# A change to a kernel

A Trainium2 kernel in raw Bass. Each change is traced through the code before it is run; then its result is given, and at the end why.

## The inputs

From the reference program:

~~~python
kernel_name = 'mk_cond_resid_d1_seqx_r2_73e926'
_drawn_inputs = setup_inputs
def setup_inputs(seed: int=0):
    np.random.seed(seed)
    _w = jnp.asarray
    def _rec_inputs():
        import jax
        import jax.numpy as jnp
        _rk = jax.random.key(seed)
        x = 0.0001044 + 1 * jax.random.normal(jax.random.fold_in(_rk, 1), (16, 512, 512), jnp.float32)
        _lenS = 512 - jax.random.randint(jax.random.fold_in(_rk, 7), (16,), 0, max(1, 512 // 4) + 1, jnp.int32)
        _lenS2 = 512 - jax.random.randint(jax.random.fold_in(_rk, 8), (16,), 0, max(1, 512 // 4) + 1, jnp.int32)
        cond_1024 = 0.00141218 + 0.997886 * jax.random.normal(jax.random.fold_in(_rk, 11), (16, 512), jnp.float32)
        return (x, cond_1024)
    x, cond_1024 = _rec_inputs()
    def _L0_cond_setup():
        import jax, jax.numpy as jnp
        import numpy as np
        B, T, C = (64, 256, 512)
        key = jax.random.key(seed)
        ks = jax.random.split(key, 17)
        s_in = 1.0 / np.sqrt(C)
        def lin(kw, kb, fan_in):
            s = 1.0 / np.sqrt(fan_in)
            W = jax.random.uniform(kw, (C, fan_in), jnp.float32, -s, s)
            b = jax.random.uniform(kb, (C,), jnp.float32, -s, s)
            return (W, b)
        Wxz, bxz = lin(ks[0], ks[1], C)
        Whz, bhz = lin(ks[2], ks[3], C)
        Wxr, bxr = lin(ks[4], ks[5], C)
        Whr, bhr = lin(ks[6], ks[7], C)
        Wxh, bxh = lin(ks[8], ks[9], C)
        Whh, bhh = lin(ks[10], ks[11], C)
        Whq, bhq = lin(ks[12], ks[13], C)
        X = jax.random.normal(ks[14], (B, T, C), jnp.float32)
        h0 = jax.random.normal(ks[15], (B, C), jnp.float32)
        return {'X': X, 'h0': h0, 'Wxz': Wxz, 'bxz': bxz, 'Whz': Whz, 'bhz': bhz, 'Wxr': Wxr, 'bxr': bxr, 'Whr': Whr, 'bhr': bhr, 'Wxh': Wxh, 'bxh': bxh, 'Whh': Whh, 'bhh': bhh, 'Whq': Whq, 'bhq': bhq}
    _L0_cond_all = _L0_cond_setup()
    _L0_cond_in = {k: v for k, v in _L0_cond_all.items() if k in ('Wxz', 'bxz', 'Whz', 'bhz', 'Wxr', 'bxr', 'Whr', 'bhr', 'Wxh', 'bxh', 'Whh', 'bhh', 'Whq', 'bhq')}
    del _L0_cond_all
    return {'x': x, 'cond_1024': cond_1024, 'L0_cond_Wxz': _L0_cond_in['Wxz'], 'L0_cond_bxz': _L0_cond_in['bxz'], 'L0_cond_Whz': _L0_cond_in['Whz'], 'L0_cond_bhz': _L0_cond_in['bhz'], 'L0_cond_Wxr': _L0_cond_in['Wxr'], 'L0_cond_bxr': _L0_cond_in['bxr'], 'L0_cond_Whr': _L0_cond_in['Whr'], 'L0_cond_bhr': _L0_cond_in['bhr'], 'L0_cond_Wxh': _L0_cond_in['Wxh'], 'L0_cond_bxh': _L0_cond_in['bxh'], 'L0_cond_Whh': _L0_cond_in['Whh'], 'L0_cond_bhh': _L0_cond_in['bhh'], 'L0_cond_Whq': _L0_cond_in['Whq'], 'L0_cond_bhq': _L0_cond_in['bhq']}
def setup_inputs(seed=0):
    import zlib
    import numpy as np
    out = dict(_drawn_inputs(seed))
    spreads = {}
    factors = {'cond_1024': 3.353,
     'L0_cond_bxz': 22.801,
     'L0_cond_Whz': 4.098,
     'L0_cond_bhz': 24.378,
     'L0_cond_Wxr': 8.0,
     'L0_cond_bxr': 200.0,
     'L0_cond_Whr': 8.0,
     'L0_cond_bhr': 200.0,
     'L0_cond_bxh': 4.701,
     'L0_cond_bhh': 4.614}
    for name, (base, spread) in spreads.items():
        noise = np.random.default_rng([zlib.crc32(name.encode()), seed]).standard_normal(out[name].shape)
        drawn = base * np.exp(spread * noise) if base else spread * noise
        out[name] = jnp.asarray(drawn.astype(out[name].dtype))
    for name, factor in factors.items():
        out[name] = (out[name] * factor).astype(out[name].dtype)
    return out
~~~

## The kernel

This version passes the check below. Lines that stand in the diff are not repeated here, as marked.

~~~python
from contextlib import ExitStack
import concourse.bass as bass
from concourse import mybir
F32 = mybir.dt.float32
ALU = mybir.AluOpType
ACT = mybir.ActivationFunctionType
P = 128
G = 4
Q = 32
B = 16
C = G * P
R, Z, H = range(3)
PARTS = [(0, 1), (1, 2), (2, 4)]
N = len(PARTS)
def gru(nc, x_t, x_res, h0, w_x, w_h, w_q, b_gate, b_out, out):
# ... lines 16 to 40 stand in the diff
        pre_t = [sb(f"pre_t{g}", [P, G, Q]) for g in range(3)]
        r_gate = sb("r_gate", [P, G, B])
        z_gate = sb("z_gate", [P, G, B])
        z_not = sb("z_not", [P, G, B])
# ... lines 45 to 58 stand in the diff
        bias_loaded = sem("bias_loaded")
# ... lines 60 to 66 stand in the diff
        xr_used = sem("xr_used")
        s1_ready = sem("s1_ready")
        s2_ready = sem("s2_ready")
        s4_ready = sem("s4_ready")
        s3_ready = sem("s3_ready")
        xb_loaded = sem("xb_loaded")
        xb_used = sem("xb_used")
        p1_done = sem("p1_done")
        p56_done = sem("p56_done")
# ... lines 76 to 85 stand in the diff
        stored = [sem("stored0"), sem("stored1")]
        pre_done = [sem("r_pre_done"), sem("z_pre_done"), sem("h_pre_done")]
        r_turned = [sem(f"r_turned{h}") for h in range(N)]
        z_turned = sem("z_turned")
        h_turned = [sem(f"h_turned{h}") for h in range(N)]
        r_ready = [sem(f"r_ready{h}") for h in range(N)]
        z_ready = sem("z_ready")
        cand_ready = [sem(f"cand_ready{h}") for h in range(N)]
        reset_ready = [sem(f"reset_ready{h}") for h in range(N)]
# ... lines 95 to 104 stand in the diff
        def turn_loop(eng, turn):
            turn(0, first=True, last=False)
            with eng.Fori(1, turns - 1) as i:
                turn(i, first=False, last=False)
            turn(turns - 1, first=False, last=True)
        @block.sync
        def _(sp):
# ... lines 112 to 202 stand in the diff
                if first and c == 0:
                    pe.wait_ge(wh_loaded[g], 16)
                for m in range(G):
                    for h, (a, _) in enumerate(PARTS):
                        if m == a and g == R:
                            pe.wait_ge(state_ready[h], t + 1)
                        if m == a and g == H:
                            pe.wait_ge(reset_ready[h], t + 1)
                    if g == H:
                        of = reset_state[:, m, B:2 * B] if s == 0 else reset_state[:, m, :]
                    else:
# ... lines 214 to 338 stand in the diff
                        act.wait_ge(r_turned[h], t + 1)
                        nc.scalar.activation(r_gate[:, a:b], pre_t[R][:, a:b, mine], ACT.Sigmoid
                                             ).then_inc(r_ready[h], 1)
# ... lines 342 to 388 stand in the diff
                nc.vector.tensor_tensor(fresh[:, a:b], z_not[:, a:b], cand[:, a:b], ALU.mult
                                        ).then_inc(fresh_ready[h], 1)
            def renew(t, h, new):
                a, b = PARTS[h]
                dve.wait_ge(fresh_ready[h], t + 1)
                nc.vector.tensor_tensor(new[:, a:b], fresh[:, a:b], kept[:, a:b], ALU.add
                                        ).then_inc(state_ready[h], 1)
            def turn(i, first, last):
                for c in range(4):
# ... lines 398 to 409 stand in the diff
                    for h, (a, b) in enumerate(PARTS):
                        dve.wait_ge(r_ready[h], t + 1)
                        nc.vector.tensor_tensor(reset_state[:, a:b, B:2 * B], r_gate[:, a:b], old[:, a:b], ALU.mult
# ... lines 413 to 420 stand in the diff
                    for h in range(N):
                        turn_pre(H, par, PARTS[h], h_turned[h])
                    take_fresh(t, 0)
                    take_fresh(t, 1)
                    renew(t, 0, new)
                    take_fresh(t, 2)
                    renew(t, 1, new)
                    renew(t, 2, new)
# ... lines 429 to 443 stand in the diff
            turn_loop(dve, turn)
            add_y(pairs - 1, 1, turns)
_W = "L0_cond_"
def kernel(**inputs):
    import numpy as _np
    import concourse.bacc as _bacc
    from concourse import mybir as _mybir
    from concourse.bass_utils import run_bass_kernel_spmd as _run
    x = _np.asarray(inputs["x"])
    batch, steps, chans = x.shape
    pairs = steps // 2
    def by_block(v):
        return v.reshape(*v.shape[:-1], G, Q, G).swapaxes(-1, -2).reshape(v.shape)
    def weight(name, blocked):
        w = _np.asarray(inputs[_W + name]).T.reshape(P, G, C)
# ... lines 459 to 477 stand in the diff
    for name, v in data.items():
        v = _np.ascontiguousarray(v)
# ... lines 480 to 486 stand in the diff
    return _np.ascontiguousarray(y.transpose(3, 0, 2, 1, 4)).reshape(batch, steps, chans)
~~~

## The check

Each version is built for the chip and then run in the instruction-level simulator with its race detector on. The run must end, and the outputs must be finite and agree with the reference within bounds. A version can fail by a data race, a semaphore race, a deadlock, NaN or inf, wrong values, a read of memory that it has not written, or a refusal by the build. The simulator fills memory that was never written with NaN and refuses most reads of bytes that still belong to an earlier tile. The race detector takes semaphore waits and drains, with what follows from them, as order. Queue order serves between TensorE's matmuls and transposes, except in the row-tile case below; on another engine it does not order a compute instruction's write after an earlier compute instruction's read, whatever the distance. It also counts as data races, when nothing orders them, two engines on one PSUM bank and 32-partition quadrant, reads included; two matmuls from different row tiles of one tiling mode into one bank and quadrant; and two Pool instructions in which different Q7 cores both read or both write the same 16 partitions, the cores being counted from each operand's start partition. A wait on an engine's compute instruction covers its earlier compute instructions. Most reads of SBUF or PSUM bytes last written under another tensor's name are refused, padding included.

## Change 1, to the kernel above

~~~diff
--- before.py
+++ after.py
@@ -16,25 +16,27 @@
     turns = x_t.shape[0]
     pairs = 2 * turns
     half = G // 2
+    W = P + P // 2
+    CW = G * W
     with ExitStack() as ctx:
         def sb(name, shape):
             return ctx.enter_context(nc.sbuf_tensor(name, shape, F32))
-        def bank(name):
-            return ctx.enter_context(nc.psum_tensor(name, [P, 512], F32))
+        def bank(name, banks=1):
+            return ctx.enter_context(nc.psum_tensor(name, [P, 512 * banks], F32))
         def sem(name):
             return ctx.enter_context(nc.semaphore(name))
-        wx = [sb(f"wx{g}", [P, G, C]) for g in range(3)]
+        wx = [sb(f"wx_{n}", [P, G, CW]) for n in "vu"]
         wh = [sb(f"wh{g}", [P, G, C]) for g in range(3)]
         wq = sb("wq", [P, G, C])
-        w_sum = [sb(f"t{n}", [P, half, C]) for n in range(1, 5)]
-        bias_in = sb("bias_in", [P, 2, 3, P])
-        bias_rows = sb("bias_rows", [P, 3, P])
+        w_sum = [sb(f"t{n}", [P, half, CW]) for n in range(1, 5)]
+        bias_in = sb("bias_in", [P, 2, 2, W])
+        bias_rows = sb("bias_rows", [P, 2, W])
         bias_out = sb("bias_out", [P, P])
         xr = sb("xr", [P, 2, G, Q])
-        x_b = sb("x_b", [P, G, Q])
+        x_b1 = sb("x_b1", [P, half, Q])
         x_sum = {n: sb(f"s{n}", [P, half, Q]) for n in range(1, 5)}
-        p16 = sb("p16", [P, P])
-        p167 = sb("p167", [P, P])
+        p16 = sb("p16", [P, W])
+        p167 = sb("p167", [P, W])
         y_io = sb("y_io", [P, 2, P])
         states = sb("states", [P, 2, G, 3 * B])
         reset_state = sb("reset_state", [P, G, 2 * B])
@@ -45,14 +47,13 @@
         cand = sb("cand", [P, G, B])
         kept = sb("kept", [P, G, B])
         fresh = sb("fresh", [P, G, B])
-        rh_bank = [bank(f"rh_bank{a}") for a in range(2)]
-        z_bank = [bank(f"z_bank{a}") for a in range(2)]
+        gates = [bank(f"gates{a}", 2) for a in range(2)]
         y_bank = bank("y_bank")
         p16_bank = bank("p16_bank")
         p5_bank = bank("p5_bank")
         p7_bank = bank("p7_bank")
         zeroed = sem("zeroed")
-        wx_loaded = [sem(f"wx_loaded{g}") for g in range(3)]
+        wx_loaded = [sem("wv_loaded"), sem("wu_loaded")]
         wh_loaded = [sem(f"wh_loaded{g}") for g in range(3)]
         wq_loaded = sem("wq_loaded")
         t_ready = [sem(f"t{n}_ready") for n in range(1, 5)]
@@ -60,7 +61,7 @@
         bias_ready = sem("bias_ready")
         h0_loaded = sem("h0_loaded")
         banks_primed = sem("banks_primed")
-        r_filled = sem("r_filled")
+        u_filled = sem("u_filled")
         p5_filled = sem("p5_filled")
         y_filled = sem("y_filled")
         xr_loaded = sem("xr_loaded")
@@ -76,10 +77,10 @@
         p7_done = sem("p7_done")
         p16_copied = sem("p16_copied")
         p167_ready = sem("p167_ready")
-        za_put = sem("za_put")
-        ha_put = sem("ha_put")
-        zb_put = sem("zb_put")
-        hb_put = sem("hb_put")
+        va_put = sem("va_put")
+        ua_put = sem("ua_put")
+        vb_put = sem("vb_put")
+        ub_put = sem("ub_put")
         y_loaded = [sem("y_loaded0"), sem("y_loaded1")]
         y_projected = sem("y_projected")
         y_added = sem("y_added")
@@ -95,10 +96,23 @@
         fresh_ready = [sem(f"fresh_ready{h}") for h in range(N)]
         state_ready = [sem(f"state_ready{h}") for h in range(N)]
         block = ctx.enter_context(nc.Block())
+        Z_AT = 512 - P
+        R_AT = (512, 512 + W)
+        H_AT = 512 + P // 2
         def flat(t):
             return t.rearrange("p m b -> p (m b)")
-        def gate_bank(g, par):
-            return z_bank[par][:, 0:P] if g == Z else rh_bank[par][:, (0 if g == R else P):(P if g == R else 2 * P)]
+        def v_cols(par):
+            return gates[par][:, Z_AT:Z_AT + W]
+        def u_cols(par):
+            return gates[par][:, H_AT:H_AT + W]
+        def gate_rows(g, par, rows):
+            if g == R:
+                return gates[par][rows, 512:512 + 2 * W].rearrange("p (a c) -> p a c", a=2)[:, :, 0:P // 2]
+            at = Z_AT if g == Z else H_AT
+            return gates[par][rows, at:at + P]
+        def gate_part(g, par, a, b):
+            at = R_AT[a // half] - (a // half) * (P // 2) if g == R else Z_AT if g == Z else H_AT
+            return gates[par][:, at + Q * a:at + Q * b]
         def state_before(c):
             par, s = divmod(c, 2)
             return states[:, 1 - par, :, 2 * B:3 * B] if s == 0 else states[:, par, :, B:2 * B]
@@ -112,91 +126,98 @@
             def load_xr(n):
                 sp.dma_start(xr[:], x_t[n]).then_inc(xr_loaded, 16)
             def load_xb(n):
-                sp.dma_start(x_b[:], x_t[n][:, 1]).then_inc(xb_loaded, 16)
+                sp.dma_start(x_b1[:], x_t[n][:, 1, half:G]).then_inc(xb_loaded, 16)
             def load_res(k, par):
                 sp.dma_start(y_io[:, par], x_res[k]).then_inc(y_loaded[par], 16)
+            def store(k, par):
+                sp.wait_ge(y_added, k + 1)
+                sp.dma_start(out[k], y_io[:, par]).then_inc(stored[par], 16)
             def turn(i, first, last):
                 if not last:
                     sp.wait_ge(xr_used, i + 1)
                     sp.wait_ge(s3_ready, i + 1)
                     load_xr(i + 1)
                 for par in range(2):
-                    k = 2 * i + par
                     if par == 1 and not last:
                         sp.wait_ge(xb_used, i + 1)
                         load_xb(i + 1)
-                    if not (first and par == 0):
-                        sp.wait_ge(y_added, k)
-                        sp.dma_start(out[k - 1], y_io[:, 1 - par]).then_inc(stored[1 - par], 16)
-                        if not (last and par == 1):
-                            sp.wait_ge(stored[1 - par], 16 * (i + par))
-                            load_res(k + 1, 1 - par)
+                    if not first:
+                        store(2 * i - 2 + par, par)
+                        sp.wait_ge(stored[par], 16 * i)
+                        load_res(2 * i + par, par)
             load_xr(0)
-            load_xb(0)
-            for g in (Z, H):
-                sp.dma_start(wx[g][:], w_x[g]).then_inc(wx_loaded[g], 16)
+            sp.dma_start(wx[0][:], w_x[0]).then_inc(wx_loaded[0], 16)
             sp.dma_start(bias_in[:], b_gate).then_inc(bias_loaded, 16)
-            sp.dma_start(wx[R][:], w_x[R]).then_inc(wx_loaded[R], 16)
+            sp.dma_start(wx[1][:], w_x[1]).then_inc(wx_loaded[1], 16)
             sp.wait_ge(zeroed, 2)
             sp.dma_start(states[:, 1, :, 2 * B:3 * B], h0).then_inc(h0_loaded, 16)
             for g in range(3):
                 sp.dma_start(wh[g][:], w_h[g]).then_inc(wh_loaded[g], 16)
+            load_xb(0)
             sp.dma_start(bias_out[:], b_out).then_inc(wq_loaded, 16)
             sp.dma_start(wq[:], w_q).then_inc(wq_loaded, 16)
             load_res(0, 0)
             load_res(1, 1)
             turn_loop(sp, turn)
-            sp.wait_ge(y_added, pairs)
-            sp.dma_start(out[pairs - 1], y_io[:, 1]).then_inc(stored[1], 16)
+            for par in range(2):
+                store(pairs - 2 + par, par)
             for par in range(2):
                 sp.wait_ge(stored[par], 16 * turns)
         @block.gpsimd
         def _(pool):
-            def sums(n, first=False):
-                x_a0, x_a1, x_b0, x_b1 = xr[:, 0, 0:half], xr[:, 0, half:G], xr[:, 1, 0:half], xr[:, 1, half:G]
+            def sum_1(n):
                 pool.wait_ge(xr_loaded, 16 * (n + 1))
-                nc.gpsimd.tensor_tensor(x_sum[1][:], x_b0, x_b1, ALU.add).then_inc(s1_ready, 1)
+                nc.gpsimd.tensor_tensor(x_sum[1][:], xr[:, 1, 0:half], xr[:, 1, half:G], ALU.add).then_inc(s1_ready, 1)
+            def sum_2(n):
                 pool.wait_ge(s1_ready, n + 1)
-                nc.gpsimd.tensor_tensor(x_sum[2][:], x_sum[1][:], x_a0, ALU.subtract).then_inc(s2_ready, 1)
+                nc.gpsimd.tensor_tensor(x_sum[2][:], x_sum[1][:], xr[:, 0, 0:half], ALU.subtract).then_inc(s2_ready, 1)
+            def sum_4(n):
                 pool.wait_ge(s2_ready, n + 1)
-                nc.gpsimd.tensor_tensor(x_sum[4][:], x_a1, x_sum[2][:], ALU.subtract).then_inc(s4_ready, 1)
-                if not first:
-                    pool.wait_ge(p7_done, n)
-                nc.gpsimd.tensor_tensor(x_sum[3][:], x_a0, x_b0, ALU.subtract).then_inc(s3_ready, 1)
+                nc.gpsimd.tensor_tensor(x_sum[4][:], xr[:, 0, half:G], x_sum[2][:], ALU.subtract).then_inc(s4_ready, 1)
+            def sum_3():
+                nc.gpsimd.tensor_tensor(x_sum[3][:], xr[:, 0, 0:half], xr[:, 1, 0:half], ALU.subtract
+                                        ).then_inc(s3_ready, 1)
             def turn(i, first, last):
                 if not last:
-                    sums(i + 1)
+                    pool.wait_ge(state_ready[N - 1], 4 * i + 2)
+                    if first:
+                        pool.wait_ge(p56_done, 1)
+                    sum_1(i + 1)
+                    pool.wait_ge(state_ready[N - 1], 4 * i + 3)
+                    sum_2(i + 1)
+                    sum_4(i + 1)
+                    pool.wait_ge(state_ready[N - 1], 4 * i + 4)
+                    sum_3()
             nc.gpsimd.memset(states[:], 0.0).then_inc(zeroed, 1)
             nc.gpsimd.memset(reset_state[:], 0.0).then_inc(zeroed, 1)
-            sums(0, first=True)
-            pool.wait_ge(wx_loaded[H], 16)
-            nc.gpsimd.tensor_tensor(w_sum[2][:], wx[H][:, half:G], wx[H][:, 0:half], ALU.subtract
+            sum_1(0)
+            sum_2(0)
+            sum_3()
+            pool.wait_ge(wx_loaded[1], 16)
+            nc.gpsimd.tensor_tensor(w_sum[2][:], wx[1][:, half:G], wx[1][:, 0:half], ALU.subtract
                                     ).then_inc(t_ready[2], 1)
+            pool.wait_ge(t_ready[1], 1)
+            nc.gpsimd.tensor_tensor(w_sum[3][:], wx[0][:, half:G], w_sum[1][:], ALU.subtract).then_inc(t_ready[3], 1)
             turn_loop(pool, turn)
         @block.tensor
         def _(pe):
-            def project_r(par, first, end):
-                of = xr[:, 0] if par == 0 else x_b
+            ALL, WIDE, NARROW = (0, W), (0, P), (P, W)
+            def products(to, at, of, w, m, cols, start=False, stop=False):
+                a, b = cols
+                for j in range(G):
+                    mm = nc.tensor.matmul(to[Q * j:Q * (j + 1), at + a:at + b], of[:, m, :], w[:, m, W * j + a:W * j + b],
+                                          start=start, stop=stop, skip_group_check=True)
+                return mm
+            def project_y(k, par, first, end):
+                if first == 0:
+                    pe.wait_ge(y_filled, k + 1)
                 for m in range(first, end):
-                    for j in range(G):
-                        mm = nc.tensor.matmul(rh_bank[par][Q * j:Q * (j + 1), 0:P], of[:, m, :],
-                                              wx[R][:, m, P * j:P * (j + 1)], start=False, stop=(m == G - 1),
-                                              skip_group_check=True)
-                return mm
-            def product(to, of, w, first=0, end=half, start=False):
-                for m in range(first, end):
-                    for j in range(G):
-                        mm = nc.tensor.matmul(to[Q * j:Q * (j + 1)], of[:, m, :], w[:, m, P * j:P * (j + 1)],
-                                              start=start and m == 0, stop=(m == half - 1), skip_group_check=True)
-                return mm
-            def project_y(k, par):
-                pe.wait_ge(y_filled, k + 1)
-                for m in range(G):
                     for j in range(G):
                         mm = nc.tensor.matmul(y_bank[Q * j:Q * (j + 1), 0:P], states[:, par, m, B:3 * B],
                                               wq[:, m, P * j:P * (j + 1)], start=False, stop=(m == G - 1),
                                               skip_group_check=True)
-                mm.then_inc(y_projected, 1)
+                if end == G:
+                    mm.then_inc(y_projected, 1)
             def recur(g, i, c, first=False):
                 t = 4 * i + c
                 par, s = divmod(c, 2)
@@ -214,125 +235,147 @@
                         of = state_before(c)[:, m] if s == 0 else states[:, par, m, 0:2 * B]
                     rows = B if s == 0 else 2 * B
                     for j in range(G):
-                        mm = nc.tensor.matmul(gate_bank(g, par)[Q * j:Q * j + rows], of,
-                                              wh[g][:, m, P * j:P * (j + 1)], start=False, stop=(m == G - 1),
-                                              skip_group_check=True)
+                        w = wh[g][:, m, P * j:P * (j + 1)]
+                        if g == R:
+                            w = w.rearrange("p (a c) -> p a c", a=2)
+                        mm = nc.tensor.matmul(gate_rows(g, par, slice(Q * j, Q * j + rows)), of, w, start=False,
+                                              stop=(m == G - 1), skip_group_check=True)
                 mm.then_inc(pre_done[g], 1)
-            def p1():
-                product(p16_bank[:, 0:P], xr[:, 0, 0:half], wx[Z][:, 0:half], start=True).then_inc(p1_done, 1)
-            def p6(first, end):
-                product(p16_bank[:, 0:P], x_sum[2], w_sum[1], first, end)
-            def p5():
-                product(p5_bank[:, 0:P], x_sum[1], w_sum[0]).then_inc(p56_done, 1)
-            def p7():
-                product(p7_bank[:, 0:P], x_sum[3], w_sum[2], start=True).then_inc(p7_done, 1)
-            def p2():
-                product(gate_bank(Z, 0), xr[:, 0, half:G], wx[Z][:, half:G])
-            def p3():
-                product(gate_bank(H, 0), x_sum[4], wx[H][:, half:G]).then_inc(xr_used, 1)
-            def p4():
-                product(gate_bank(Z, 1), x_b[:, half:G], w_sum[3]).then_inc(xb_used, 1)
+            def p1(m, cols):
+                return products(p16_bank, 0, xr[:, 0, 0:half], wx[0][:, 0:half], m, cols,
+                                start=(m == 0 and cols[0] == 0), stop=(m == half - 1))
+            def p6(m, cols):
+                return products(p16_bank, 0, x_sum[2], w_sum[1], m, cols, stop=(m == half - 1))
+            def p5(m):
+                return products(p5_bank, 0, x_sum[1], w_sum[0], m, ALL, stop=(m == half - 1))
+            def p7(m, cols):
+                return products(p7_bank, 0, x_sum[3], w_sum[2], m, cols, start=(m == 0 and cols[0] == 0),
+                                stop=(m == half - 1))
+            def p2(m, cols):
+                return products(gates[0], Z_AT, xr[:, 0, half:G], wx[0][:, half:G], m, cols)
+            def p3(m):
+                return products(gates[0], H_AT, x_sum[4], wx[1][:, half:G], m, ALL)
+            def p4(m, cols):
+                return products(gates[1], Z_AT, x_b1, w_sum[3], m, cols)
             def turn(i, first, last):
                 recur(R, i, 0, first)
                 recur(Z, i, 0, first)
-                pe.wait_ge(r_filled, 2 * i + 2)
-                pe.wait_ge(xb_loaded, 16 * (i + 1))
-                project_r(1, 0, 1)
+                if not first:
+                    pe.wait_ge(s3_ready, i + 1)
+                    p7(0, WIDE)
                 recur(H, i, 0, first)
                 if first:
+                    pe.wait_ge(s2_ready, 1)
+                    pe.wait_ge(t_ready[1], 1)
+                    for m in range(half):
+                        p6(m, ALL)
+                    pe.wait_ge(p5_filled, 1)
+                    for m in range(half):
+                        mm = p5(m)
+                    mm.then_inc(p56_done, 1)
+                    pe.wait_ge(s3_ready, 1)
                     pe.wait_ge(t_ready[2], 1)
-                pe.wait_ge(s3_ready, i + 1)
-                p7()
+                    p7(0, WIDE)
+                p7(0, NARROW)
+                p7(1, ALL).then_inc(p7_done, 1)
                 if not first:
-                    project_y(2 * i - 1, 1)
+                    project_y(2 * i - 1, 1, 0, G)
                 recur(R, i, 1)
                 recur(Z, i, 1)
-                pe.wait_ge(hb_put, i + 1)
-                project_r(1, 1, 2)
+                if not last:
+                    pe.wait_ge(xr_loaded, 16 * (i + 2))
+                    if first:
+                        pe.wait_ge(p16_copied, 1)
+                    p1(0, WIDE)
                 recur(H, i, 1)
-                project_r(1, 2, G)
+                if not last:
+                    p1(0, NARROW)
+                    p1(1, ALL).then_inc(p1_done, 1)
+                pe.wait_ge(xb_loaded, 16 * (i + 1))
                 if first:
                     pe.wait_ge(t_ready[3], 1)
-                pe.wait_ge(zb_put, i + 1)
-                p4()
-                if not last:
-                    pe.wait_ge(xr_loaded, 16 * (i + 2))
-                    p1()
+                pe.wait_ge(vb_put, i + 1)
+                for m in range(half):
+                    for cols in (WIDE, NARROW):
+                        mm = p4(m, cols)
+                mm.then_inc(xb_used, 1)
+                if not last:
+                    pe.wait_ge(s1_ready, i + 2)
+                    pe.wait_ge(p5_filled, i + 2)
+                    p5(0)
                 recur(R, i, 2)
                 recur(Z, i, 2)
                 if not last:
                     pe.wait_ge(s2_ready, i + 2)
-                    pe.wait_ge(za_put, i + 2)
-                    p6(0, 1)
+                    pe.wait_ge(va_put, i + 2)
+                    p6(0, WIDE)
                 recur(H, i, 2)
                 if not last:
-                    p6(1, half)
-                    pe.wait_ge(p5_filled, i + 2)
-                    p5()
+                    p6(0, NARROW)
+                    p6(1, ALL)
+                    p5(1).then_inc(p56_done, 1)
                 if first:
                     pe.wait_ge(wq_loaded, 2 * 16)
-                project_y(2 * i, 0)
+                project_y(2 * i, 0, 0, G if last else G - 1)
                 recur(R, i, 3)
                 recur(Z, i, 3)
                 if not last:
-                    pe.wait_ge(r_filled, 2 * i + 3)
-                    pe.wait_ge(ha_put, i + 2)
-                    project_r(0, 0, 1)
+                    p2(0, WIDE)
                 recur(H, i, 3)
                 if not last:
-                    project_r(0, 1, G)
-                    p2()
-                    pe.wait_ge(s4_ready, i + 2)
-                    p3()
+                    project_y(2 * i, 0, G - 1, G)
+                    pe.wait_ge(ua_put, i + 1)
+                    p2(0, NARROW)
+                    for cols in (WIDE, NARROW):
+                        p2(1, cols)
+                    pe.wait_ge(s4_ready, i + 1)
+                    for m in range(half):
+                        mm = p3(m)
+                    mm.then_inc(xr_used, 1)
             pe.wait_ge(zeroed, 2)
+            zeros = reset_state[:, 0, :], flat(reset_state[:])
             for j in range(G):
                 rows = slice(Q * j, Q * (j + 1))
-                for to in (*rh_bank, *z_bank, y_bank, p5_bank):
-                    nc.tensor.matmul(to[rows, 0:P], reset_state[:, 0, :], flat(reset_state[:]), start=True, stop=True)
-                for to in rh_bank:
-                    mm = nc.tensor.matmul(to[rows, P:2 * P], reset_state[:, 0, :], flat(reset_state[:]), start=False,
-                                          stop=True, skip_group_check=True)
+                for to, at in ((gates[0], Z_AT), (gates[0], 512), (gates[1], Z_AT), (gates[1], 512), (y_bank, 0), (p5_bank, 0)):
+                    nc.tensor.matmul(to[rows, at:at + P], *zeros, start=True, stop=True)
+                for to, at in ((gates[0], 512), (gates[1], 512), (p5_bank, 0)):
+                    mm = nc.tensor.matmul(to[rows, at + P:at + 2 * P], *zeros, start=False, stop=True,
+                                          skip_group_check=True)
             mm.then_inc(banks_primed, 1)
             pe.wait_ge(xr_loaded, 16)
-            pe.wait_ge(wx_loaded[Z], 16)
-            p1()
-            pe.wait_ge(za_put, 1)
-            p2()
-            pe.wait_ge(s2_ready, 1)
-            pe.wait_ge(t_ready[1], 1)
-            p6(0, half)
-            pe.wait_ge(p5_filled, 1)
-            p5()
-            pe.wait_ge(ha_put, 1)
-            pe.wait_ge(wx_loaded[R], 16)
-            pe.wait_ge(r_filled, 1)
-            project_r(0, 0, G)
-            pe.wait_ge(s4_ready, 1)
-            p3()
+            pe.wait_ge(wx_loaded[0], 16)
+            for m in range(half):
+                mm = p1(m, ALL)
+            mm.then_inc(p1_done, 1)
+            pe.wait_ge(va_put, 1)
+            pe.wait_ge(u_filled, 1)
+            for m in range(half):
+                for cols in (WIDE, NARROW):
+                    p2(m, cols)
+            pe.wait_ge(wx_loaded[1], 16)
+            for m in range(G):
+                mm = products(gates[0], H_AT, xr[:, 0], wx[1], m, ALL)
+            mm.then_inc(xr_used, 1)
             turn_loop(pe, turn)
             for h in range(N):
                 pe.wait_ge(state_ready[h], 2 * pairs + 1)
-            project_y(pairs - 1, 1)
+            project_y(pairs - 1, 1, 0, G)
         @block.scalar
         def _(act):
-            def fill_r(par):
-                nc.scalar.copy(gate_bank(R, par), bias_rows[:, R]).then_inc(r_filled, 1)
             def fill_p5():
-                nc.scalar.copy(p5_bank[:, 0:P], bias_rows[:, H]).then_inc(p5_filled, 1)
+                nc.scalar.copy(p5_bank[:, 0:W], bias_rows[:, 1]).then_inc(p5_filled, 1)
             def fill_y(k):
                 act.wait_ge(y_added, k)
                 nc.scalar.copy(y_bank[:, 0:P], bias_out[:]).then_inc(y_filled, 1)
             def copy_p16(n):
                 act.wait_ge(p56_done, n + 1)
-                nc.scalar.copy(p16[:], p16_bank[:, 0:P]).then_inc(p16_copied, 1)
+                nc.scalar.copy(p16[:], p16_bank[:, 0:W]).then_inc(p16_copied, 1)
             def turn(i, first, last):
                 for c in range(4):
                     t = 4 * i + c
-                    par, s = divmod(c, 2)
-                    mine = slice(B * s, B * (s + 1))
-                    if c == 2 and not last:
-                        act.wait_ge(hb_put, i + 1)
-                        fill_p5()
+                    mine = slice(B * (c % 2), B * (c % 2 + 1))
+                    if c == 1 and first:
+                        copy_p16(0)
                     elif c == 3 and not last:
                         copy_p16(i + 1)
                     for h, (a, b) in enumerate(PARTS):
@@ -342,47 +385,53 @@
                     act.wait_ge(z_turned, t + 1)
                     nc.scalar.activation(z_not[:], pre_t[Z][:, :, mine], ACT.Sigmoid, scale=-1.0)
                     nc.scalar.activation(z_gate[:], pre_t[Z][:, :, mine], ACT.Sigmoid).then_inc(z_ready, 1)
+                    if c == 0 and not first:
+                        fill_y(2 * i - 1)
+                    elif c == 1 and not last:
+                        act.wait_ge(ub_put, i + 1)
+                        fill_p5()
+                    elif c == 2 and first:
+                        act.wait_ge(wq_loaded, 2 * 16)
+                        nc.scalar.copy(y_bank[:, 0:P], bias_out[:]).then_inc(y_filled, 1)
+                    elif c == 2:
+                        fill_y(2 * i)
+                    elif c == 3 and last:
+                        fill_y(pairs - 1)
                     for h, (a, b) in enumerate(PARTS):
                         act.wait_ge(h_turned[h], t + 1)
                         nc.scalar.activation(cand[:, a:b], pre_t[H][:, a:b, mine], ACT.Tanh
                                              ).then_inc(cand_ready[h], 1)
-                    if s == 1:
-                        if not last:
-                            fill_r(par)
-                        if first and par == 0:
-                            act.wait_ge(wq_loaded, 2 * 16)
-                            nc.scalar.copy(y_bank[:, 0:P], bias_out[:]).then_inc(y_filled, 1)
-                        else:
-                            fill_y(2 * i + par)
             act.wait_ge(bias_ready, 1)
             act.wait_ge(banks_primed, 1)
+            act.wait_ge(va_put, 1)
+            nc.scalar.copy(u_cols(0), bias_rows[:, 1]).then_inc(u_filled, 1)
             fill_p5()
-            fill_r(0)
-            fill_r(1)
-            copy_p16(0)
             turn_loop(act, turn)
         @block.vector
         def _(dve):
             def turn_pre(g, par, part, done):
                 a, b = part
-                nc.vector.transpose(flat(pre_t[g][:, a:b]), gate_bank(g, par)[:, Q * a:Q * b]).then_inc(done, 1)
+                nc.vector.transpose(flat(pre_t[g][:, a:b]), gate_part(g, par, a, b)).then_inc(done, 1)
             def add_y(k, par, loads):
                 dve.wait_ge(y_loaded[par], 16 * loads)
                 dve.wait_ge(y_projected, k + 1)
                 nc.vector.tensor_tensor(y_io[:, par, :], y_bank[:, 0:P], y_io[:, par, :], ALU.add
                                         ).then_inc(y_added, 1)
-            def put_za(n):
+            def put_va(n):
                 dve.wait_ge(p1_done, n + 1)
-                nc.vector.tensor_tensor(gate_bank(Z, 0), p16_bank[:, 0:P], bias_rows[:, Z], ALU.add).then_inc(za_put, 1)
-            def put_ha(n):
+                nc.vector.tensor_tensor(v_cols(0), p16_bank[:, 0:W], bias_rows[:, 0], ALU.add).then_inc(va_put, 1)
+            def put_ua(n):
                 dve.wait_ge(p16_copied, n + 1)
-                nc.vector.tensor_tensor(gate_bank(H, 0), p16[:], p5_bank[:, 0:P], ALU.add).then_inc(ha_put, 1)
-            def put_b(n):
+                nc.vector.tensor_tensor(u_cols(0), p16[:], p5_bank[:, 0:W], ALU.add).then_inc(ua_put, 1)
+            def put_ub(n, first):
+                if first:
+                    dve.wait_ge(p16_copied, 1)
                 dve.wait_ge(p7_done, n + 1)
-                nc.vector.tensor_tensor(p167[:], p16[:], p7_bank[:, 0:P], ALU.add).then_inc(p167_ready, 1)
+                nc.vector.tensor_tensor(p167[:], p16[:], p7_bank[:, 0:W], ALU.add).then_inc(p167_ready, 1)
                 dve.wait_ge(p167_ready, n + 1)
-                nc.vector.tensor_tensor(gate_bank(H, 1), p167[:], p5_bank[:, 0:P], ALU.add).then_inc(hb_put, 1)
-                nc.vector.tensor_tensor(gate_bank(Z, 1), p167[:], bias_rows[:, Z], ALU.add).then_inc(zb_put, 1)
+                nc.vector.tensor_tensor(u_cols(1), p167[:], p5_bank[:, 0:W], ALU.add).then_inc(ub_put, 1)
+            def put_vb():
+                nc.vector.tensor_tensor(v_cols(1), p167[:], bias_rows[:, 0], ALU.add).then_inc(vb_put, 1)
             def take_fresh(t, h):
                 a, b = PARTS[h]
                 dve.wait_ge(cand_ready[h], t + 1)
@@ -398,12 +447,17 @@
                     t = 4 * i + c
                     par, s = divmod(c, 2)
                     old, new = state_before(c), state_before((c + 1) % 4)
-                    if c == 1:
-                        put_b(i)
-                    elif c == 2 and not last:
-                        put_za(i + 1)
+                    if c == 0 and not first:
+                        add_y(2 * i - 2, 0, i)
+                    elif c == 1:
+                        put_ub(i, first)
+                    elif c == 2:
+                        if not last:
+                            put_va(i + 1)
+                        if not first:
+                            add_y(2 * i - 1, 1, i)
                     elif c == 3 and not last:
-                        put_ha(i + 1)
+                        put_ua(i + 1)
                     dve.wait_ge(pre_done[R], t + 1)
                     for h in range(N):
                         turn_pre(R, par, PARTS[h], r_turned[h])
@@ -413,8 +467,10 @@
                                                 ).then_inc(reset_ready[h], 1)
                     dve.wait_ge(pre_done[Z], t + 1)
                     turn_pre(Z, par, (0, G), z_turned)
-                    if s == 1 and not (first and par == 0):
-                        add_y(2 * i + par - 1, 1 - par, i + par)
+                    if c == 1:
+                        put_vb()
+                    elif c == 3 and last:
+                        add_y(pairs - 2, 0, turns)
                     dve.wait_ge(z_ready, t + 1)
                     nc.vector.tensor_tensor(kept[:], z_gate[:], old, ALU.mult)
                     dve.wait_ge(pre_done[H], t + 1)
@@ -429,15 +485,13 @@
             dve.wait_ge(bias_loaded, 16)
             nc.vector.tensor_tensor(bias_rows[:], bias_in[:, 0], bias_in[:, 1], ALU.add).then_inc(bias_ready, 1)
             dve.wait_ge(bias_ready, 1)
-            put_za(0)
-            dve.wait_ge(wx_loaded[H], 16)
-            nc.vector.tensor_tensor(w_sum[0][:], wx[H][:, 0:half], wx[Z][:, 0:half], ALU.subtract
+            dve.wait_ge(banks_primed, 1)
+            put_va(0)
+            dve.wait_ge(wx_loaded[1], 16)
+            nc.vector.tensor_tensor(w_sum[0][:], wx[1][:, 0:half], wx[0][:, 0:half], ALU.subtract
                                     ).then_inc(t_ready[0], 1)
             dve.wait_ge(t_ready[0], 1)
-            nc.vector.tensor_tensor(w_sum[1][:], wx[H][:, half:G], w_sum[0][:], ALU.subtract).then_inc(t_ready[1], 1)
-            put_ha(0)
-            dve.wait_ge(t_ready[1], 1)
-            nc.vector.tensor_tensor(w_sum[3][:], wx[Z][:, half:G], w_sum[1][:], ALU.subtract).then_inc(t_ready[3], 1)
+            nc.vector.tensor_tensor(w_sum[1][:], wx[1][:, half:G], w_sum[0][:], ALU.subtract).then_inc(t_ready[1], 1)
             dve.wait_ge(h0_loaded, 16)
             for h in range(N):
                 dve.sem_inc(state_ready[h], 1)
@@ -459,19 +513,24 @@
         return by_block(w) if blocked else w
     def bias(name):
         return _np.asarray(inputs[_W + name])
+    def in_vu(r, z, h):
+        r, z, h = (v.reshape(*v.shape[:-1], G, P) for v in (r, z, h))
+        return _np.concatenate([z, r[..., :P // 2], h, r[..., P // 2:]], axis=-1)
     def in_rows(v):
-        return _np.repeat(v.reshape(G, P), Q, axis=0)
+        return _np.repeat(v.reshape(G, -1), Q, axis=0)
     data = {
         "x_t": x.reshape(batch, pairs // 2, 2, 2, P, G).transpose(1, 4, 2, 5, 3, 0).reshape(pairs // 2, P, 2, G, Q),
         "x_res": x.reshape(batch, pairs, 2, G, P).transpose(1, 3, 2, 0, 4).reshape(pairs, P, P),
         "h0": _np.asarray(inputs["cond_1024"]).T.reshape(P, G, batch),
-        "b_gate": _np.stack([_np.stack([in_rows(by_block(bias(a + g))) for g in "rzh"], axis=1) for a in ("bx", "bh")],
-                            axis=1),
+        "b_gate": _np.stack([in_rows(in_vu(*(by_block(bias(a + g)) for g in "rzh"))).reshape(P, 2, -1)
+                             for a in ("bx", "bh")], axis=1),
         "b_out": in_rows(bias("bhq")),
         "w_q": weight("Whq", False),
     }
+    vu = in_vu(*(weight("Wx" + g, True) for g in "rzh"))
+    for n, part in zip("vu", _np.split(vu, 2, axis=-1)):
+        data["w_x" + n] = part.reshape(P, G, -1)
     for g in "rzh":
-        data["w_x" + g] = weight("Wx" + g, True)
         data["w_h" + g] = weight("Wh" + g, True)
     nc = _bacc.Bacc("TRN2", target_bir_lowering=False, num_devices=1)
     arrays, a = {}, {}
@@ -480,7 +539,7 @@
         arrays[f"in_{name}"] = v
         a[name] = nc.dram_tensor(f"in_{name}", v.shape, _mybir.dt.from_np(v.dtype), kind="ExternalInput").ap()
     out = nc.dram_tensor("out", (pairs, P, P), _mybir.dt.float32, kind="ExternalOutput").ap()
-    gru(nc, a["x_t"], a["x_res"], a["h0"], [a["w_x" + g] for g in "rzh"], [a["w_h" + g] for g in "rzh"], a["w_q"],
+    gru(nc, a["x_t"], a["x_res"], a["h0"], [a["w_x" + n] for n in "vu"], [a["w_h" + g] for g in "rzh"], a["w_q"],
         a["b_gate"], a["b_out"], out)
     r = _run(nc, [arrays], core_ids=[0])
     y = _np.asarray(r.results[0]["out"]).reshape(pairs, G, 2, batch, P)
~~~

### Trace

1. Diff, in order.
 - Allocations: `W`=192, `CW`=768; `wx` becomes v and u; `w_sum`, biases, `p16`, `p167` widen; `x_b` becomes `x_b1`; `gates[a]` takes two banks.
 - Semaphores: `u_filled`, `va_put`, `ua_put`, `vb_put`, `ub_put` replace older ones.
 - Helpers: `Z_AT`=384, `R_AT`=(512,704), `H_AT`=576, `gate_rows`, `gate_part`.
 - SP: load order and y stores.
 - Pool: sums spread over the turn; `w_sum[3]` moved here.
 - PE: products split WIDE/NARROW; priming; prologue.
 - ACT: fills and `copy_p16` moved.
 - DVE: puts and `add_y` moved.
 - Host: `in_vu` packing.

2. Space. PSUM: 2×2 + y, p16, p5, p7 = 8 banks, exactly full. SBUF: two wx at 12288 B, four w_sum at 6144 B, three wh and wq at 8192 B give 81920 B, plus small tiles, far below the limit.

3. Do the columns agree? v is 384:576, z in 384:512 and r0 in 512:576. u is 576:768, h in 576:704 and r1 in 704:768. `gate_rows(R)` takes 512:896 as 2×192 and keeps 64 of each: 512:576 and 704:768. `gate_part(R)` for (0,1) gives 512:544, for (1,2) 544:576, for (2,4) 640+64=704:768. Host order is z, r0, h, r1, split at 192; bias becomes (P,2,192). All agree. Matmuls on v use WIDE (ends at 512) and NARROW (starts at 512), so none crosses a bank; `p3` ALL stays in the second bank. The crossing accesses are fp32 VectorE writes.

4. Accumulate bits. Priming with start=True covers 384:512 and 512:640, then start=False covers 640:768; both `gates` are fully set over 384:768. p5 is primed to 256. No later start touches them. In p16 and p7, start comes only with `m == 0 and cols[0] == 0`; it clears the bank's bits, as the Trainium skill's PSUM page states, before NARROW, which then overwrites, and m=1 adds. Correct.

5. Prologue. DVE waits `banks_primed` and `p1_done` 1, then writes v. ACT waits `va_put` 1, then fills u in the shared bank. PE waits both before `p2`. The direct product `xr[:, 0]` by `wx[1]` supplies u of turn 0, so `ua_put` starts at 0. Could Pool's `w_sum[3]` read `wx[0]` unordered? It waits `t_ready[1]`, which follows `put_va(0)`, `p1_done` and PE's `wx_loaded[0]` wait. Ordered.

6. Turn 0. After recur(H,0), PE waits s2, t_ready[1], `p5_filled` 1, giving `p56_done` 1, then p7 and `p7_done` 1. ACT c=1 copies p16; DVE c=1 waits `p16_copied` 1 and `p7_done` 1. PE's `p1(0, WIDE)` waits `p16_copied` 1. None of these waits on a later event.

7. Pool. `sum_1(i+1)` overwrites `x_sum[1]`. For i=0, p5 is after recur(H,0), so `state_ready` 2 would not cover it; `pool.wait_ge(p56_done, 1)` does, and also covers `sum_2(0)`'s read, since PE had waited `s2_ready` 1. For i=5, p5 ended in turn 4, before the recurrence behind `state_ready` 22. `sum_2` waits 23, and p6 is older. `sum_4` follows p3 of the previous turn. `sum_3` waits 24, after p7 at c=0. Counts: s1, s2, s3 reach i+2 and s4 reaches i+1, matching PE. PE asks for s1 at the end of c=1 and for s2 in c=2, after the states Pool needs.

8. xr reload: SP waits `xr_used` i+1 and `s3_ready` i+1; `sum_3` is Pool's last reader, and `xr_used` follows PE's last product. `x_b1` is guarded by `xb_used`. At i=126 the loads are for 127; turn 127 skips them.

9. Shared gate banks, par 0. `put_va(i+1)` at c=2 writes both banks of `gates[0]`. PE finished c=1 before `p1_done` i+2, and until `va_put` works on `gates[1]`, p5 and states. DVE's own reads at c=1 are covered through r_ready, z_ready, and for H through cand_ready. At c=3 PE's `p2(0, WIDE)` can overlap `put_ua`: is that a collision? WIDE is 384:512, bank 0 of the pair; u is 576:768, bank 1. NARROW waits `ua_put` i+1. They never meet.

10. Par 1. `put_ub` at c=1 waits `p7_done` i+1, after recur(R,i,0) took the states that follow turn i-1's transposes. `put_vb` comes later; PE is in `gates[0]` or p16 until `vb_put` i+1. p167 is not rewritten before the next `p7_done`, which follows PE's `vb_put` wait. Within a step, H is written to the bank from which R was read only after `reset_ready`, issued behind all R transposes.

11. p16 and p5. PE's next p1 follows its `ua_put` i wait, itself behind `p16_copied` i+1. ACT rewrites SBUF `p16` at c=3 after its `ub_put` i+1 wait. `fill_p5` at c=1 waits that too; p5(0) waits `p5_filled` i+2. `put_ua` waits a copy that follows `p56_done` i+2.

12. y. Turn i: DVE c=0 adds 2i-2, ACT fills 2i-1, PE projects it after recur(H,0); DVE c=2 adds it, ACT fills 2i, PE projects three blocks at c=2 and the fourth at c=3. That fourth reads `states[:, 0]`, first overwritten at next turn's c=0 behind a later `pre_done[H]`. Last turn 127: project 254 whole at c=2, add at c=3 (`y_projected` 255), fill 255, project after `state_ready` 513. Stores per slot: 127 + 1 = 128, matching 16*turns. `load_res` waits `stored` 16i. No cycle appears.

13. Values. u_b = p1+p6+p7+p5, v_b = p1+p6+p7+p4 with T4 negated as `wx[0]` half minus `w_sum[1]`, u_a = p1+p6+p5+p3, v_a = p1+p2. Bias v enters v once; bias u enters through p5 once in each u, and directly for turn 0. Pushing r through these sums costs only fp32 rounding.

14. Weighing: no fault found. The riskiest access is `p2(0, WIDE)` beside `put_ua`, closed by `Z_AT = 512 - P`, which leaves z alone in its bank; next is `sum_1(1)` against the late first p5, closed by the wait on `p56_done`. Forecast: it passes.

Verdict before the run: it passes the check (chance of passing: 88 in 100).

### Result

The version passed the check. It also gave the right result on a Trainium2 chip.

## Why change 1 passed

A near version failed with a data race:

~~~text
RaceCondition: Single-core race (core 0)
READ(s2) without proper synchronization with prior op WRITE(s2) which is Pool instruction #9, but this READ is only synchronized with Pool instructions through #6.
Prior Instruction I-148 :  PL TensorTensor wait:S[s1_ready]>=1 out=[dt.float32@s2_set:[[64, 128], [1, 64]]] in=[dt.float32@s1_set:[[64, 128], [1, 64]], dt.float32@xr_set:[[256, 128], [1, 64]]] op=AluOpType.subtract  update:S[s2_ready]++1
[cut]
~~~

From that version to this one:

~~~diff
--- before.py
+++ after.py
@@ -166,7 +166,8 @@
         @block.gpsimd
         def _(pool):
-            def sums_12(n):
+            def sum_1(n):
                 pool.wait_ge(xr_loaded, 16 * (n + 1))
                 nc.gpsimd.tensor_tensor(x_sum[1][:], xr[:, 1, 0:half], xr[:, 1, half:G], ALU.add).then_inc(s1_ready, 1)
+            def sum_2(n):
                 pool.wait_ge(s1_ready, n + 1)
                 nc.gpsimd.tensor_tensor(x_sum[2][:], x_sum[1][:], xr[:, 0, 0:half], ALU.subtract).then_inc(s2_ready, 1)
@@ -179,13 +180,17 @@
             def turn(i, first, last):
                 if not last:
+                    pool.wait_ge(state_ready[N - 1], 4 * i + 2)
+                    if first:
+                        pool.wait_ge(p56_done, 1)
+                    sum_1(i + 1)
                     pool.wait_ge(state_ready[N - 1], 4 * i + 3)
-                    sums_12(i + 1)
+                    sum_2(i + 1)
+                    sum_4(i + 1)
                     pool.wait_ge(state_ready[N - 1], 4 * i + 4)
-                    sum_4(i + 1)
-                    pool.wait_ge(p7_done, i + 1)
                     sum_3()
             nc.gpsimd.memset(states[:], 0.0).then_inc(zeroed, 1)
             nc.gpsimd.memset(reset_state[:], 0.0).then_inc(zeroed, 1)
-            sums_12(0)
+            sum_1(0)
+            sum_2(0)
             sum_3()
             pool.wait_ge(wx_loaded[1], 16)
@@ -261,4 +266,5 @@
                 recur(H, i, 0, first)
                 if first:
+                    pe.wait_ge(s2_ready, 1)
                     pe.wait_ge(t_ready[1], 1)
                     for m in range(half):
@@ -295,4 +301,5 @@
                 mm.then_inc(xb_used, 1)
                 if not last:
+                    pe.wait_ge(s1_ready, i + 2)
                     pe.wait_ge(p5_filled, i + 2)
                     p5(0)
@@ -318,5 +325,5 @@
                 if not last:
                     project_y(2 * i, 0, G - 1, G)
-                    pe.wait_ge(ua_put, i + 2)
+                    pe.wait_ge(ua_put, i + 1)
                     p2(0, NARROW)
                     for cols in (WIDE, NARROW):
~~~

The place that could most easily break is the first use of `x_sum[2]`. In turn 0 the tensor engine runs `p6(m, ALL)` on the sum that Pool writes in `sum_2(0)`, and only `pe.wait_ge(s2_ready, 1)` orders the read after that write. The other wait there, `t_ready[1]`, is raised by the vector engine behind the weight sums and says nothing of Pool's sums.

The near version lacks that line. Its message names the write as I-148, Pool instruction #9, with `wait:S[s1_ready]>=1`, output `s2_set` and `update:S[s2_ready]++1`: this is `sum_2(0)`. The reader knew Pool only through #6, likely from `zeroed`. The printed part of the message does not name the reader; it is likely the first `p6`.

The same wait also serves `p5(m)`, which reads `x_sum[1]`: `sum_2` waited for `s1_ready` first, so `s2_ready` 1 implies that `sum_1(0)` is done. The weights `w_sum[0]` and `w_sum[1]` are covered by `t_ready[1]`.

The deciding rule comes from the message and the stated check: a read on another engine needs a semaphore path to the write. The Trainium skill's overview agrees that engines synchronize only through semaphores. This version passed in the simulator and gave the right result on the chip; the near version on a chip is not run.

The trace in hindsight. The forecast was right. Step 6 decided the place that failed in the near version: it lists the waits on s2 and `t_ready[1]` before the first `p6` and `p5`. Step 7 uses the same wait when it says that "PE had waited `s2_ready` 1". Neither step said that `t_ready[1]` alone gives no order with Pool's sums, and step 14 ranked other accesses as riskiest. The recounts hold: 81920 B for the large weights, eight PSUM banks, 128 stores per slot, `state_ready` 513, and the sums of products in step 13. The pass settles the doubts about overlap of `p2(0, WIDE)` with `put_ua`, and about reuse of `x_sum[1]`. No step rested on left-out lines.

To carry over. When the first pass of a product is moved to a new place in the tensor engine's stream, check each operand's writer separately: a wait for the weights from the vector engine does not order a read of sums that Pool writes, unless a semaphore path leads from Pool's write to the vector engine's increment.
